# A change to a kernel

A Trainium2 kernel in raw Bass. Each change is traced through the code before it is run; then its result is given, and at the end why.

## The inputs

From the reference program:

~~~python
kernel_name = 'mk_conv_seq_d4_conv_nhwc768_r4_d43897'
~~~

The reference program's inputs, by name, type and shape:

~~~text
x: float32 [4, 16, 16, 192]
L0_conv_norm1_scale: float32 [192]
L0_conv_norm1_bias: float32 [192]
L0_conv_qkv_w: float32 [192, 576]
L0_conv_qkv_b: float32 [576]
L0_conv_rel_pos_h: float32 [27, 16]
L0_conv_rel_pos_w: float32 [27, 16]
L0_conv_proj_w: float32 [192, 192]
L0_conv_proj_b: float32 [192]
L0_conv_norm2_scale: float32 [192]
L0_conv_norm2_bias: float32 [192]
L0_conv_fc1_w: float32 [192, 768]
L0_conv_fc1_b: float32 [768]
L0_conv_fc2_w: float32 [768, 192]
L0_conv_fc2_b: float32 [192]
L1_conv_w1: float32 [8, 24, 24, 2]
L1_conv_b1: float32 [8, 24, 2]
L1_conv_w2: float32 [8, 24, 24, 2]
L1_conv_b2: float32 [8, 24, 2]
L2_conv_ln1_w: float32 [192]
L2_conv_ln1_b: float32 [192]
L2_conv_qkv_w: float32 [192, 576]
L2_conv_qkv_b: float32 [576]
L2_conv_proj_w: float32 [192, 192]
L2_conv_proj_b: float32 [192]
L2_conv_rel_pos_h: float32 [27, 16]
L2_conv_rel_pos_w: float32 [27, 16]
L2_conv_ln2_w: float32 [192]
L2_conv_ln2_b: float32 [192]
L2_conv_fc1_w: float32 [192, 768]
L2_conv_fc1_b: float32 [768]
L2_conv_fc2_w: float32 [768, 192]
L2_conv_fc2_b: float32 [192]
L3_conv_w1: float32 [2, 8, 24, 24]
L3_conv_b1: float32 [2, 8, 24]
L3_conv_w2: float32 [2, 8, 24, 24]
L3_conv_b2: float32 [2, 8, 24]
~~~

## The kernel

This version passes the check below. Parts that the changes do not touch are left out, as marked.

~~~python
from contextlib import ExitStack
import numpy as np
import concourse.bass as bass
from concourse import mybir
F32 = mybir.dt.float32
ALU = mybir.AluOpType
ACT = mybir.ActivationFunctionType
AX = mybir.AxisListType.X
IMAGES, SIDE, CH = 4, 16, 192
WIN = 14
EDGE = SIDE - WIN
PLACES = SIDE * SIDE
TOKENS = IMAGES * PLACES
TILES = TOKENS // 128
HALF = CH // 2
# ... lines 16 to 19 left out
HEADS, HD = 12, 16
SLOTS = HEADS // 4
GROUP = 2 * HD
# ... lines 23 to 25 left out
MAIN_KEYS = WIN * WIN
MAX_ROW, PAD_ROW, ONE_ROW = 2 * WIN, 2 * WIN + 1, GROUP - 1
# ... lines 28 to 33 left out
UNITS = 2 * SLOTS
PER_GROUP = 3
PAD_BLOCKS = UNITS * 4
BIG = 1e30
HALF_COLS = SIDE // 2 + 1
MODES = SIDE * HALF_COLS
# ... lines 40 to 45 left out
EPS = (1e-6, 1e-5)
# ... lines 47 to 49 left out
FOLD = HALF + 1
# ... lines 51 to 54 left out
VALUE_HALF = (0, 1, 0)
OTHER_HALF = [(n + HD) % GROUP for n in range(GROUP)]
# ... lines 57 to 62 left out
    for at in range(n):
# ... lines 64 to 77 left out
        for at, (b, r, w) in enumerate(real):
# ... lines 79 to 82 left out
def _edge_codes():
    asking, asked = np.zeros((32, 2, 2, EDGE_REAL), np.float32), np.zeros((32, 2, 2, EDGE_KEYS), np.float32)
    for kind in range(2):
        rows = HD * (1 - kind) + np.arange(WINDOWS)
        for e, real in enumerate(_edge_places()):
            for at, (b, r, w) in enumerate(real):
                one = rows[IMAGES + b % 2 if r >= WIN and w >= WIN else b]
                asking[one, kind, e, at] = 1.0
                asked[rows, kind, e, at] = -BIG
                asked[one, kind, e, at] = 0.0
# ... lines 93 to 104 stand in the diff
    return slice(at, at + QUART)
def _read(r):
    return slice(SHIFT * (1 - r), SHIFT * (1 - r) + QUART)
def _by_modes(table, left):
    out = np.zeros((128, 2 + IMAGES, PLACES))
    out[:, 0:2] = table[:, :FULL].transpose(1, 0, 2)
    for b, rows in enumerate(left):
        for (part, k), (sign, src) in rows.items():
# ... lines 113 to 115 left out
def constants():
# ... lines 117 to 131 left out
    inverse = _by_modes(np.fft.irfft2(spec, s=(SIDE, SIDE), norm="ortho").reshape(2, MODES, PLACES),
# ... lines 133 to 143 left out
    for half in range(2):
# ... lines 145 to 168 left out
def taken_out(j):
    who = PROJ[j][3]
    return who, sum(2 if p[:2] in (("c", 0), ("c", 2)) else 1 for p in PROJ[:j + 1] if p[3] == who)
def queries_out(j):
    who, count = taken_out(j)
    return who, count - 1
def produced(j):
    return sum(4 if p[0] in ("rel_h", "rel_w") else 1 for p in PROJ[:j + 1])
def job(kind, group, part):
# ... lines 178 to 190 stand in the diff
    return u // 2
def queries(b):
    return MAIN_KEYS if b < EDGES else EDGE_REAL
def key_tiles(b):
    return 2 if b < EDGES else PER_GROUP
def steps_of_group(n):
    return 2 * key_tiles(GROUPS[n][1])
# ... lines 198 to 202 left out
def quarter(steps, q):
    return range(-(-steps * q // 4), -(-steps * (q + 1) // 4))
# ... lines 205 to 211 left out
def edge_row(l, step):
    names = list(ROW_STEPS)
    return l * sum(ROW_STEPS.values()) + sum(ROW_STEPS[n] for n in names[:names.index(step) + 1])
def stats_taken(g):
    return 9 * g + 4
def means_taken(g):
    return 9 * g + 8
def variances_taken(g):
    return 9 * g + 9
def out_bank(b):
# ... lines 222 to 235 stand in the diff
    pass
def build(nc, t, out):
    ctx = ExitStack()
    with ctx:
        def sb(name, shape):
            return ctx.enter_context(nc.sbuf_tensor(name, shape, F32))
# ... lines 242 to 245 left out
        m.bank = [m.banks[:, i] for i in range(8)]
# ... lines 247 to 266 left out
        m.log = sb("log_of_sums", [128, 2, PER_GROUP * 128])
        m.recip = sb("recip", [128, 2, PER_GROUP * 128])
        m.inverse = sb("inverse_sums", [128, 2, PER_GROUP * 128])
        m.part = sb("divided_part", [128, 2, PER_GROUP * 128])
# ... lines 271 to 282 left out
        m.q, at = carve(att, 0, 128, SLOTS, TOKENS)
        m.r, at = carve(att, at, 128, SLOTS, TOKENS)
        m.k, at = carve(att, at, 128, 2, TOKENS)
        m.oT, _ = carve(att, at, 128, 2, TOKENS)
# ... lines 287 to 289 left out
        m.xf, at = carve(arena, 0, 128, 2, 2, IMAGES * MODES)
        m.o2, at = carve(arena, at, 128, 2, IMAGES, CH)
        m.o2_left, at = carve(arena, at, 128, CH)
        m.clip1, at = carve(arena, at, 128, 2, 2 * CH)
        m.o1, at = carve(arena, at, 128, 2, 2, IMAGES * MODES)
        m.mix, at = carve(arena, 0, 128, IMAGES, 2, 2, FOLD)
        m.ef, at = carve(arena, at, 128, 2, 2, 2, FOLD)
        m.hpart, at = carve(arena, at, 128, 2, 2 * MODES)
        m.z, at = carve(arena, at, 128, 2, IMAGES, MODES)
        m.an, at = carve(arena, at, 128, 2, IMAGES * MODES)
        m.ak, at = carve(arena, at, 128, 2, IMAGES * MODES)
        qflat = att
        m.o1n, at = carve(qflat, 0, 128, 2, 2, IMAGES * MODES)
        m.o2k, at = carve(qflat, at, 128, 2, IMAGES * MODES)
        m.s, at = carve(qflat, at, 128, 2, IMAGES * MODES)
        m.clip3, at = carve(qflat, at, 128, 2, IMAGES * MODES)
        m.hs, at = carve(qflat, at, 128, 2, IMAGES * MODES)
        m.hef, at = carve(qflat, at, 128, 2, 2, MODES)
        m.gb, at = carve(qflat, at, 128, 2, IMAGES, CH)
        m.gb_left, at = carve(qflat, at, 128, CH)
        m.folded, at = carve(qflat, at, 128, IMAGES, 2, 2, FOLD)
# ... lines 311 to 348 left out
        def attention_sems(l):
# ... lines 350 to 362 left out
            s.turned = [sem(f"turned{l}_{pair}") for pair in range(2)]
            s.probs, s.pv = sem(f"probs{l}"), sem(f"pv{l}")
            s.pv_out, s.inverted, s.weighed = sem(f"pv_out{l}"), sem(f"inverted{l}"), sem(f"weighed{l}")
            s.divided, s.inverses_moved = sem(f"divided{l}"), sem(f"inverses_moved{l}")
            return s
        A = [attention_sems(0), attention_sems(1)]
# ... lines 369 to 381 left out
        def inner(ap):
            return raster(ap)[:, :, 0:WIN, 0:WIN]
        def pieces(ap, e):
            wide = raster(ap)
            if e == 0:
                return wide[:, 0:2, :, WIN:SIDE], wide[:, 2:4, 0:WIN, WIN:SIDE]
            return wide[:, 0:2, WIN:SIDE, 0:WIN], wide[:, 2:4, WIN:SIDE, :]
        def in_pieces(ap, e):
            first = 2 * SIDE * EDGE if e == 0 else 2 * WIN * EDGE
            rows = (SIDE, WIN) if e == 0 else (EDGE, EDGE)
            return [ap[:, at].rearrange("k (b r w) -> k b r w", b=2, r=r) for at, r in zip((slice(0, first), slice(first, EDGE_REAL)), rows)]
# ... lines 393 to 409 left out
        def key_rows(b):
            return slice(0, 128 if b < EDGES else EDGE_KEYS)
        def values_of(n, j, tile):
            slot, b = GROUPS[n]
            at = 2 * b + tile
            if b == EDGES:
                slot, e = divmod(units(n)[tile], 2)
                at = TILES + e
            lo = V_BLOCK[slot] + GROUP * j
# ... lines 419 to 424 stand in the diff
        def v_values(tile, rows=slice(None)):
            wide = m.v[rows, tile, 0:SLOTS * V_STEP].rearrange("k (s n) -> k s n", s=SLOTS)
            return wide[:, :, 0:4 * GROUP].rearrange("k s (h c) -> k s h c", c=GROUP)[:, :, :, 0:HD]
        def channels(padded, b, tile, half):
# ... lines 429 to 439 left out
        def logged(g):
            return 4 * g + 1
# ... lines 442 to 445 left out
        def max_rows_of(n, block):
# ... lines 447 to 451 left out
            dst = m.r[MAX_ROW::GROUP, slot, PLACES * b:PLACES * (b + 1)].rearrange("j (a q) -> j a q", a=2)[:, :, lo:lo + 32]
# ... lines 453 to 455 left out
        def _(sp):
# ... lines 457 to 488 left out
            def move_edge_rows(s, b, piece):
                if piece >= 2 * EDGE:
                    src = 128 - EDGE * SIDE + SIDE * (piece - 2 * EDGE)
                    wide, at = (WIN, EDGE * WIN * b + WIN * (piece - 2 * EDGE)) if b < 2 else (EDGE * SIDE, 2 * EDGE * WIN + EDGE * SIDE * (b - 2))
                    to, of = m.v[at:at + wide, TILES + 1], m.v[src:src + wide, 2 * b + 1]
                else:
                    tile, col = divmod(piece, EDGE)
                    tall = SIDE if b < 2 else WIN
                    rows, at = min(tall - 8 * tile, 8), EDGE * (SIDE * min(b, 2) + WIN * max(b - 2, 0) + 8 * tile) + col
                    to = m.v[at:at + EDGE * (rows - 1) + 1:EDGE, TILES]
                    of = m.v[WIN + col:WIN + col + SIDE * (rows - 1) + 1:SIDE, 2 * b + tile]
                sp.dma_start(to, of).then_inc(s.v_moved, 16)
            for l in range(2):
# ... lines 502 to 521 left out
                for j in range(4):
                    sp.dma_start(m.k[GROUP * j:GROUP * j + HD, 1], m.k[GROUP * j + HD:GROUP * (j + 1), 1]).then_inc(s.k_moved, 16)
                if l == 0:
                    sp.wait_ge(v_ones_set, 3 + SLOTS)
# ... lines 526 to 549 left out
        def _(pool):
            pool.memset(m.v[:, TILES:TILES + 2, :], 0.0).then_inc(v_ones_set, 1)
            pool.wait_ge(v_ones_set, 1)
            for slot in range(SLOTS):
                pool.memset(v_part(slot, 1 - VALUE_HALF[slot]), 1.0).then_inc(v_ones_set, 1)
            pool.memset(m.v[:, 0:TILES, 8 * GROUP:2 * V_STEP], 0.0).then_inc(v_ones_set, 1)
            pool.memset(m.v[:, 0:TILES, 2 * V_STEP + 4 * GROUP:], 0.0).then_inc(v_ones_set, 1)
            pool.memset(m.edgeR[:, :, EDGE_REAL:], 0.0)
            def attention(l, x_ready):
                s, wl = A[l], w[l]
                pool.wait_ge(s.proj_in.dve, taken_out(job("rel_w", SIDE // 2 - 1, 0))[1])
                for e in range(2):
                    for slot in range(SLOTS):
                        for to, of in zip(in_pieces(m.edgeR[:, 2 * slot + e], e), pieces(m.r[:, slot], e)):
                            ins = pool.tensor_copy(to, of)
                    ins.then_inc(edge_rows, 1)
# ... lines 566 to 568 left out
                def edge(slot):
# ... lines 570 to 578 left out
                            pool.tensor_scalar(to, of, c["slot_cols"][:, SLOTS + slot:SLOTS + slot + 1], None, ALU.mult)
                    bias, own = wl["vecs"][:, 13 + slot:14 + slot], m.edgeK[:, 2 * slot:2 * slot + 2]
                    pool.tensor_copy(own[:, :, EDGE_REAL:], bias.unsqueeze(2).broadcast_to([128, 2, PADS])).then_inc(s.edge_inputs, 1)
                    pool.wait_ge(s.edge_inputs, edge_masked(slot))
                    pool.tensor_tensor(own, own, c["key_codes"][:, kind], ALU.add).then_inc(s.edge_inputs, 1)
                def shift_pads():
                    pool.wait_ge(edge_rows, edge_row(l, "largest"))
                    rel = m.edgeT[:, :, 0:2 * WIN].rearrange("k n (d i) -> k n d i", d=2)
                    for part, at in enumerate((slice(0, EDGE), slice(EDGE, WIN))):
                        least = m.padmax[:, :, :, part].unsqueeze(3).broadcast_to([128, PAD_BLOCKS, 2, at.stop - at.start])
                        pool.tensor_tensor(m.padexp[:, :, :, at], rel[:, :, :, at], least, ALU.subtract).then_inc(edge_rows, 1)
                def pad_rows():
# ... lines 591 to 598 stand in the diff
                    pool.wait_ge(s.inverses_moved, n + 1)
# ... lines 600 to 641 stand in the diff
                        b = n - 2
                        x_ready(pool, b)
                        pool.wait_ge(s.bias_scaled, 2)
                        pool.tensor_tensor(m.xb[:, b], m.x[:, b], wl["rows"][:, 0:1].broadcast_to([128, 2, CH]), ALU.add)\
                            .then_inc(s.bias_added, 1)
# ... lines 647 to 653 left out
            pool.tensor_scalar(f1.w1[:, 2], f1.w1[:, 1], -1.0, None, ALU.mult).then_inc(weights_mixed, 1)
            lower, upper = slice(0, 64), slice(64, 128)
            pool.tensor_tensor(f3.mix1[:, 0], f3.w[:, 0], f3.w[:, 1], ALU.add).then_inc(half_set, 1)
# ... lines 657 to 662 left out
            pool.tensor_scalar(imag, imag, -1.0, None, ALU.mult).then_inc(weights_mixed, 1)
# ... lines 664 to 666 left out
            pool.tensor_tensor(f3.mix_nk[upper], f3.pairs[upper, 0], f3.pairs[upper, 1], ALU.add).then_inc(half_set, 1)
            pool.wait_ge(half_set, 6)
            pool.tensor_tensor(f3.mix_k[lower], f3.pairs[lower, 0], f3.pairs[lower, 1], ALU.add).then_inc(half_set, 1)
            pool.wait_ge(half_set, 7)
            for mixed in (f3.mix1, f3.mix_k, f3.mix_diag, f3.mix_nk):
                pool.tensor_scalar(mixed[:], mixed[:], 0.5, None, ALU.mult).then_inc(weights_mixed, 1)
            pool.wait_ge(weights_mixed, 6)
            pool.wait_ge(ident_loaded, 16)
            pool.tensor_tensor(f3.mix_diag[:], f3.mix_diag[:], c["ident"][:, :].unsqueeze(1).broadcast_to([128, 2, 128]), ALU.add).then_inc(weights_mixed, 1)
            for n, side in enumerate((-LAMBDA, LAMBDA)):
                pool.tensor_scalar(f3.bounds[:, n], f3.b[:, 6:8], -1.0, side, ALU.mult, ALU.add).then_inc(weights_mixed, 1)
            attention(1, lambda eng, b: eng.wait_ge(S1.inv.dve, b + 1))
        @block.tensor
        def _(pe):
# ... lines 681 to 692 left out
            def out_project(s, wl, b):
                pe.wait_ge(s.weighed, attended(OUT_AT[b] - 1))
                for tile in range(2):
                    for part in range(2):
                        at = PLACES * b + 128 * tile
                        last = mm(m.bank[out_bank(b)][:, CH * tile:CH * (tile + 1)], m.oT[:, part, at:at + 128], wl["proj"][:, part],
                                  start=part == 0, stop=part == 1)
                last.then_inc(s.out_proj.pe, 1)
# ... lines 701 to 706 left out
            def project(l):
                s, wl = A[l], w[l]
                for short, jobs in ((False, range(CHUNKS)), (True, range(CHUNKS)), (False, range(CHUNKS, 2 * CHUNKS)), (True, range(CHUNKS, 2 * CHUNKS))):
                    if short and 0 in jobs:
                        turn_norm(s.ln[0], 0, 1)
                    for j in jobs:
# ... lines 713 to 715 left out
                        if kind == "c":
# ... lines 717 to 720 left out
                            ins = mm(bank[:, :], wl["qkv"][rows, half, 128 * g:128 * (g + 1)], m.yT[rows, half, 512 * part:512 * (part + 1)],
# ... lines 722 to 757 left out
            def score(l, h, steps):
# ... lines 759 to 777 left out
                for step in steps:
                    with_rel = step % 2
                    for j in heads:
# ... lines 781 to 795 left out
                        ins = mm(o, asking, asked, start=not with_rel, stop=bool(with_rel))
                        if step == steps_of(h) - 1:
                            ins.then_inc(s.scores, 1)
            def steps_of(h):
                return steps_of_group(h // 2) if in_pairs(h) else 2
            def turn(l, n, pair, steps):
                s = A[l]
                slot, b = GROUPS[n]
                heads = range(4) if pair is None else range(2 * pair, 2 * pair + 2)
                cols = queries(b)
                if 0 in steps:
                    if n == 0:
                        pe.wait_ge(s.bias_scaled, 2)
                    elif pair == 0:
                        pe.wait_ge(s.probs, 4 * n - 2)
                    else:
                        pe.wait_ge(s.probs, 4 * n)
                    if n >= 2:
                        pe.wait_ge(s.pv_out, min(n - 1, N_GROUPS - 4))
                    at, landed = max_landed(n)
                    pe.wait_ge(s.max_rows[at], landed)
                for step in steps:
                    tile, with_rel = divmod(step, 2)
                    for j in heads:
                        last = mm(m.bank[4 + j][key_rows(b), cols * tile:cols * (tile + 1)], keys_of(n, j, tile)[with_rel],
                                  queries_of(n, j, tile)[with_rel], start=not with_rel, stop=bool(with_rel))
                        if step == steps_of_group(n) - 1:
                            last.then_inc(s.turned[j // 2], 1)
            def weigh(l, n):
                s = A[l]
                slot, b = GROUPS[n]
                if weighed_in(n) == 4:
                    pe.wait_ge(s.probs, 4 * (n + 1) + 1)
                else:
                    pe.wait_ge(s.probs, 4 * (n + 1))
                    pe.wait_ge(s.max, 2 * N_GROUPS - 1 if weighed_in(n) == 0 else 2 * N_GROUPS)
                cols = queries(b)
                if b == EDGES:
                    pe.wait_ge(s.v_moved, 16 * EDGE_ROWS)
                for tile in range(key_tiles(b)):
                    out_at = slice(0, cols) if b < EDGES else slice(128 * tile, 128 * tile + cols)
                    for j in range(4):
                        last = mm(m.bank[weighed_in(n)][row(j), out_at], values_of(n, j, tile),
                                  m.probsT[key_rows(b), n % P_RING, j, cols * tile:cols * (tile + 1)],
                                  start=b == EDGES or tile == 0, stop=b == EDGES or tile == 1)
                        if tile == key_tiles(b) - 1:
                            last.then_inc(s.pv, 1)
            def attention(l):
                s, wl = A[l], w[l]
# ... lines 845 to 862 left out
                for part in range(2):
                    last = mm(m.bank[2][:, 0:CH], wl["vecs"][:, 16 + part:17 + part].broadcast_to([128, 128]), wl["proj"][:, part],
                              start=part == 0, stop=part == 1)
                last.then_inc(s.out_proj.pe, 1)
                score(l, 2 * FIRST, range(steps_of(2 * FIRST)))
# ... lines 868 to 896 stand in the diff
                    if not short:
                        if j in (0, HID_TILES):
                            pe.wait_ge(s.ln[1].act, g + 1)
                            pe.wait_ge(s.ln[1].dve, g + 1)
                        if j == 0:
                            pe.wait_ge(s.out_proj.dve, 2)
                        elif j >= 8:
                            pe.wait_ge(s.fc1.act, j - 7)
                    rows, half = rest_rows(j) if short else slice(0, 128), (j + short) % 2
                    ins = mm(m.bank[j % 8][:, :], wl["fc1"][rows, half, 128 * hid:128 * (hid + 1)], m.yT[rows, half, 512 * g:512 * (g + 1)],
                             start=not short, stop=short)
                    if short:
                        ins.then_inc(s.fc1.pe, 1)
# ... lines 910 to 924 left out
            def spectral1():
# ... lines 926 to 969 left out
                def inverse(b):
# ... lines 971 to 973 left out
                            last = mm(m.bank[4 + b][:, CH * tile:CH * (tile + 1)], c["inverse"][:, row, 128 * tile:128 * (tile + 1)], o2,
                                      start=n == 0, stop=n == 2)
# ... lines 976 to 1078 left out
        def _(act):
            run = nc.scalar.activation
            def load_table(func, at=0):
                run(m.spare[:, at:at + 1], m.spare[:, 3:4], func)
            def root(ln, g):
                act.wait_ge(ln.stats, variances_taken(g))
                own = slice(4 * g, 4 * g + 4)
                run(m.std[:, own], m.var[:, own], ACT.Ln).then_inc(ln.std, 1)
                act.wait_ge(ln.std, logged(g))
                run(m.rstd[:, own], m.std[:, own], ACT.Exp, scale=-0.5).then_inc(ln.std, 1)
                if shared(ln, g):
                    act.wait_ge(ln.rstd, g + 1)
                    for i in (4 * g + 2, 4 * g + 3):
                        run(m.xn[:, i], m.x[:, i // 2, i % 2], ACT.Identity, scale=m.rstd[:, i:i + 1], bias=m.shift[:, i:i + 1]).then_inc(ln.std, 1)
            def take_norm(wl, ln, bank0, col, g):
                act.wait_ge(ln.pe, 2 * g + 1)
                run(m.yT[:, 0, 512 * g:512 * (g + 1)], m.bank[bank0 + 2 * g][:, :], ACT.Identity,
                    scale=wl["vecs"][:, col:col + 1], bias=wl["vecs"][:, col + 2:col + 3]).then_inc(ln.act, 1)
            def attention(l):
                s, wl = A[l], w[l]
# ... lines 1099 to 1105 left out
                for j, (kind, g, part, who) in enumerate(PROJ):
# ... lines 1107 to 1110 left out
                    if kind == "c":
                        for slot in range(2):
                            cols = slice(512 * part, 512 * (part + 1))
                            by = c["slot_cols"][:, slot:slot + 1], m.q_bias[:, l, slot:slot + 1]
                            ins = run(m.q[:, slot, cols], bank[:, :], ACT.Identity, scale=by[0], bias=by[1])
                        ins.then_inc(s.proj_in.act, 1)
                        for slot in range(2):
                            by = c["slot_cols"][:, slot:slot + 1], m.q_bias[:, l, slot:slot + 1]
                            ins = run(by_columns(m.qw[:, slot, cols]), bank[:, :].rearrange("k (b r w) -> k b w r", b=2, r=SIDE), ACT.Identity,
                                      scale=by[0], bias=by[1])
                    elif kind == "rel_h":
                        ins = run(m.r[:, :, :].rearrange("k s (b r w) -> k r (s b) w", b=IMAGES, r=SIDE)[:, 2 * g:2 * g + 2],
                                  bank[:, 0:2 * 192].rearrange("k (r n w) -> k r n w", r=2, w=SIDE), ACT.Identity, bias=c["slot_cols"][:, 2 * SLOTS:2 * SLOTS + 1])
                    elif kind == "v":
                        for tile in range(2):
                            ins = run(v_values(2 * g + tile), bank[:, CH * tile:CH * (tile + 1)].rearrange("k (s h c) -> k s h c", s=SLOTS, c=HD), ACT.Copy)
                    ins.then_inc(s.proj_in.act, 1)
                def take_weighed(n):
# ... lines 1129 to 1154 stand in the diff
                    act.dma_start(*max_rows_of(0, block)).then_inc(s.max_rows[0], 16)
                for n, (slot, b) in enumerate(GROUPS):
                    cols, keys = key_tiles(b) * queries(b), key_rows(b)
                    for pair in range(2):
                        act.wait_ge(s.turned[pair], 2 * (n + 1))
                        if pair == 0 and n >= P_RING:
                            act.wait_ge(s.pv, 4 * (n - P_RING + 1))
# ... lines 1162 to 1179 stand in the diff
                root(s.ln[1], 1)
                load_table(ACT.Gelu)
                for j in range(2 * HID_TILES):
                    g, hid = divmod(j, HID_TILES)
                    if j == 3:
                        take_norm(wl, s.ln[1], 4, 9, 1)
                    act.wait_ge(s.fc1.pe, j + 1)
                    run(m.hidT[:, hid, 512 * g:512 * (g + 1)], m.bank[j % 8][:, :], ACT.Gelu, bias=wl["cols"][:, hid:hid + 1])\
                        .then_inc(s.fc1.act, 1)
            def spectral1():
                for j in range(0, 8, 2):
# ... lines 1191 to 1195 left out
                    run(left, src[:, :, FULL:MODES], ACT.Copy, scale=1.0 / SIDE).then_inc(S1.fwd.act, 1)
                for j in range(0, 8, 2):
# ... lines 1198 to 1200 left out
                    run(m.o1[:, half, 0, cols], m.bank[4 + j % 4][:, 0:cols.stop - cols.start], ACT.Relu,
                        bias=f1.b1[:, 2 * half:2 * half + 1]).then_inc(S1.mlp1.act, 1)
            def spectral3():
# ... lines 1204 to 1209 left out
                run(m.hpart[0:FOLD, 0, :], m.bank[0][0:FOLD, 0:2 * MODES], ACT.Copy).then_inc(S3.fwd.act, 1)
# ... lines 1211 to 1214 left out
                for g in range(2):
                    act.wait_ge(S3.chan.pe, 2 * g + 1)
                    run(m.ak[:, 0, 2 * MODES * g:2 * MODES * (g + 1)], m.bank[4 + 2 * g][:, 0:2 * MODES], ACT.Copy).then_inc(S3.chan.act, 1)
                for j in range(0, 8, 2):
                    half, g = j // 4, j // 2 % 2
                    act.wait_ge(S3.mlp1.pe, j + 1)
                    run(m.o1n[:, half, 0, 2 * MODES * g:2 * MODES * (g + 1)], m.bank[j % 4][:, 0:2 * MODES], ACT.Relu,
                        bias=f3.b[:, 2 * half:2 * half + 1]).then_inc(S3.mlp1.act, 1)
                for j in range(4):
                    half, g = divmod(j, 2)
                    act.wait_ge(S3.o2k.pe, j + 1)
                    run(m.o2k[:, half, 2 * MODES * g:2 * MODES * (g + 1)], m.bank[4 + j][:, 0:2 * MODES], ACT.Identity,
                        bias=f3.b[:, 4 + half:5 + half]).then_inc(S3.o2k.act, 1)
                even, odd = slice(0, HALF), slice(1, FOLD)
                def unfold(mix):
                    act.wait_ge(S3.back.pe, 3 + mix)
                    for part in range(2):
                        dst, src = m.gb[:, part, 2 * mix], m.bank[6 + mix][:, FOLD * part:FOLD * (part + 1)]
                        run(dst[:, 0:HALF], src[:, even], ACT.Copy)
                        ins = run(dst[:, HALF:CH], src[:, odd], ACT.Copy, scale=-1.0 if part else 1.0)
                    ins.then_inc(S3.back.act, 1)
                act.wait_ge(S3.back.pe, 1)
                run(m.hpart[:, 0, 0:2 * FOLD], m.bank[4][:, 0:2 * FOLD], ACT.Copy).then_inc(S3.back.act, 1)
# ... lines 1238 to 1240 left out
                run(m.gb_left[:, HALF:CH], m.bank[0][:, odd], ACT.Identity, scale=f3.b[:, 8:9], bias=f3.b[:, 9:10]).then_inc(S3.back.act, 1)
# ... lines 1242 to 1244 left out
            act.dma_start(c["slot_cols"][:], t["slot_cols"]).then_inc(columns_loaded, 16)
# ... lines 1246 to 1248 left out
            spectral1()
            attention(1)
            spectral3()
        @block.vector
        def _(dve):
# ... lines 1254 to 1260 stand in the diff
                        dve.wait_ge(A[0].loaded["vecs"], 16 * 2)
                    dve.tensor_scalar(m.yT[:, 1, 512 * g:512 * (g + 1)], m.bank[bank0 + 2 * g + 1][:, :],
                                      wl["vecs"][:, col + 1:col + 2], wl["vecs"][:, col + 3:col + 4], ALU.mult, ALU.add).then_inc(ln.dve, 1)
                for g in range(2):
                    for b in (2 * g, 2 * g + 1):
                        if b == IMAGES - (2 if first else 1):
                            take_norm(0)
                        if b >= taken:
                            x_ready(b)
                            take_stats(ln, b)
                    dve.wait_ge(ln.stats, stats_taken(g))
                    for i in range(4 * g, 4 * g + 4):
                        dve.bn_aggr(m.meanvar[:, i], m.stats[:, i]).then_inc(ln.stats, 1)
                    dve.wait_ge(ln.stats, means_taken(g))
                    dve.tensor_scalar(m.var[:, 4 * g:4 * g + 4], m.meanvar[:, 4 * g:4 * g + 4, 1], eps, None, ALU.add).then_inc(ln.stats, 1)
                    dve.wait_ge(ln.std, rooted(g))
# ... lines 1277 to 1284 stand in the diff
                    if g == 0 and behind:
                        behind()
                take_norm(1)
            def attention(l, x_ready, meanwhile=None):
                s, wl = A[l], w[l]
                def first_input(b):
                    x_ready(b)
                    if b == 2:
                        dve.wait_ge(s.loaded["vecs"], 16 * 2)
                        dve.wait_ge(columns_loaded, 16)
                        dve.tensor_tensor(m.q_bias[:, l], wl["vecs"][:, 4:7], c["slot_cols"][:, 0:SLOTS], ALU.mult).then_inc(s.bias_scaled, 1)
                        dve.wait_ge(s.bias_scaled, 1)
                def add_output(b):
                    dve.wait_ge(s.out_proj.pe, b + 2)
                    dve.wait_ge(s.bias_added, b + 1)
                    dve.tensor_tensor(m.x[:, b], m.bank[out_bank(b)][:, 0:2 * CH].rearrange("k (t c) -> k t c", t=2), m.xb[:, b], ALU.add)\
                       .then_inc(s.out_proj.dve, 1)
                    dve.wait_ge(s.out_proj.dve, b + 1)
                normalise(wl, s.ln[0], first_input, EPS[l], 0, 0, behind=meanwhile, first=l == 0)
                def take_job(j):
# ... lines 1305 to 1307 left out
                    if kind == "c":
                        cols = slice(512 * part, 512 * (part + 1))
                        if g == 2:
                            by = c["slot_cols"][:, 2:3], m.q_bias[:, l, 2:3]
                            dve.tensor_scalar(m.q[:, 2, cols], bank[:, :], *by, ALU.mult, ALU.add).then_inc(s.proj_in.dve, 1)
                            dve.tensor_scalar(by_columns(m.qw[:, 2, cols]), bank[:, :].rearrange("k (b r w) -> k b w r", b=2, r=SIDE), *by,
                                              ALU.mult, ALU.add)
                        ins = dve.tensor_scalar(m.k[:, g - 1, cols], bank[:, :], wl["vecs"][:, 6 + g:7 + g], None, ALU.add)
                    else:
# ... lines 1317 to 1319 left out
                        ins = dve.tensor_tensor(at, bank[:, 0:2 * 192].rearrange("k (w n) -> k w n", w=2), at, ALU.add)
                    ins.then_inc(s.proj_in.dve, 1)
                def take_max(h):
                    n, part = divmod(h, 2)
                    slot, b = GROUPS[n]
                    at = m.negmax[:, n % 2]
                    dve.wait_ge(s.scores, scored(h))
                    if not in_pairs(h):
                        dve.tensor_reduce(at[:, 0:8].rearrange("k (j a) -> k a j", a=2)[:, part], m.banks[:, 4 * part:4 * part + 4, 0:MAIN_KEYS],
                                          AX, ALU.max, negate=True).then_inc(s.max, 1)
                    else:
                        rows, keys = (slice(0, 128), MAIN_KEYS) if b < EDGES else (slice(0, EDGE_REAL), EDGE_KEYS)
                        tiles = key_tiles(b)
                        dve.tensor_reduce(at[rows, 2 * tiles * part:2 * tiles * (part + 1)].rearrange("k (j a) -> k j a", a=tiles),
                                          m.banks[rows, 2 * part:2 * part + 2, 0:tiles * keys].rearrange("k j (a n) -> k j a n", a=tiles),
                                          AX, ALU.max, negate=True).then_inc(s.max, 1)
                    if part == 0:
                        return
                    if n >= M_RING:
                        ring, landed = max_landed(n - M_RING)
                        dve.wait_ge(s.max_rows[ring], landed)
                    if l == 0 and n == 0:
                        dve.wait_ge(ones_set, 2)
                    dve.wait_ge(s.max, h + 1)
                    dve.transpose(m.negmaxT[:, n % M_RING], at).then_inc(s.maxT, 1)
                def move_inverses(n):
                    ring = n % 2
# ... lines 1347 to 1354 stand in the diff
                def take_pad_max():
                    dve.wait_ge(edge_rows, edge_row(l, "turned"))
                    rel = m.edgeT[:, :, 0:2 * WIN].rearrange("k n (d i) -> k n d i", d=2)
                    for part, at in enumerate((slice(0, EDGE), slice(EDGE, WIN))):
                        dve.tensor_reduce(m.padmax[:, :, :, part], rel[:, :, :, at], AX, ALU.max).then_inc(edge_rows, 1)
                def sum_pads():
                    dve.wait_ge(edge_rows, edge_row(l, "raised"))
                    for part, at in enumerate((slice(0, EDGE), slice(EDGE, WIN))):
                        dve.tensor_reduce(m.padsum[:, :, :, part], m.padexp[:, :, :, at], AX, ALU.add).then_inc(edge_rows, 1)
                def log_pads():
                    dve.wait_ge(edge_rows, edge_row(l, "logged"))
                    dve.scalar_tensor_tensor(m.padlog[:], m.padmax[:], 4.0, m.padlog[:], ALU.mult, ALU.add).then_inc(edge_rows, 1)
# ... lines 1367 to 1369 left out
                for j, (kind, g, part, who) in enumerate(PROJ):
                    if who == "dve":
                        take_job(j)
                for h in range(2 * FIRST):
                    take_max(h)
                dve.wait_ge(s.out_proj.pe, 1)
                dve.wait_ge(s.loaded["rows"], 16)
# ... lines 1377 to 1403 stand in the diff
                    dve.tensor_tensor(m.x[:, b], m.bank[4 + b][:, 0:2 * CH].rearrange("k (t c) -> k t c", t=2), m.xb[:, b], ALU.add)\
                       .then_inc(s.fc2.dve, 1)
                    if l == 1:
                        fold(b)
            def spectral1():
                for j in range(1, 8, 2):
# ... lines 1410 to 1414 left out
                    dve.tensor_scalar(left, src[:, :, FULL:MODES], 1.0 / SIDE, None, ALU.mult).then_inc(S1.fwd.dve, 1)
                for j in range(1, 8, 2):
# ... lines 1417 to 1419 left out
                    dve.tensor_scalar(m.o1[:, half, 1, cols], m.bank[4 + j % 4][:, 0:cols.stop - cols.start],
                                      f1.b1[:, 2 * half + 1:2 * half + 2], 0.0, ALU.add, ALU.max).then_inc(S1.mlp1.dve, 1)
# ... lines 1422 to 1440 left out
            def fold(b):
# ... lines 1442 to 1445 left out
                dve.tensor_tensor(m.folded[:, b, :, 0, 1:HALF], near, far, ALU.add).then_inc(S3.folded, 1)
                dve.tensor_tensor(m.folded[:, b, :, 1, 1:HALF], near, far, ALU.subtract).then_inc(S3.folded, 1)
                dve.tensor_copy(m.folded[:, b, :, 0, 0::HALF], m.x[:, b, :, 0::CH - 1]).then_inc(S3.folded, 1)
            def spectral3():
# ... lines 1450 to 1452 left out
                dve.tensor_tensor(m.ef[:], m.folded[:, 0:2], m.folded[:, 2:4], ALU.add).then_inc(S3.ef, 1)
                dve.wait_ge(S3.ef, 1)
                dve.tensor_tensor(m.mix[:, 0], m.ef[:, 0], m.ef[:, 1], ALU.add).then_inc(S3.mixed, 1)
# ... lines 1456 to 1535 left out
def _pair(blocks, half, r, at=0):
# ... lines 1537 to 1550 left out
        for at, v in ((0, g(s1)), (2, g(b1)), (9, g(s2)), (11, g(b2))):
# ... lines 1552 to 1555 left out
        for at, v in zip((4, 7, 6), chunks(qb, kb)):
            vecs[:, at] = v[0]
        vecs[:, 5], vecs[:, 8] = vecs[:, 4], vecs[:, 6]
        for slot in range(SLOTS):
# ... lines 1560 to 1587 left out
    for half, r in both:
# ... lines 1589 to 1618 left out
~~~

## The check

Each version is built for the chip and then run in the instruction-level simulator with its race detector on. The run must end, and the outputs must be finite and agree with the reference within bounds. A version can fail by a data race, a semaphore race, a deadlock, NaN or inf, wrong values, a read of memory that it has not written, or a refusal by the build. The simulator fills memory that was never written with NaN and refuses most reads of bytes that still belong to an earlier tile. The race detector takes semaphore waits and drains, with what follows from them, as order. Queue order serves between TensorE's matmuls and transposes, except in the row-tile case below; on another engine it does not order a compute instruction's write after an earlier compute instruction's read, whatever the distance. It also counts as data races, when nothing orders them, two engines on one PSUM bank and 32-partition quadrant, reads included; two matmuls from different row tiles of one tiling mode into one bank and quadrant; and two Pool instructions in which different Q7 cores both read or both write the same 16 partitions, the cores being counted from each operand's start partition. A wait on an engine's compute instruction covers its earlier compute instructions. Most reads of SBUF or PSUM bytes last written under another tensor's name are refused, padding included.

## Change 1, to the kernel above

~~~diff
--- before.py
+++ after.py
@@ -93,12 +93,14 @@
             asked[rows[:IMAGES], kind, e, EDGE_REAL + 1 - e] = -BIG
     return np.tile(asking, (4, 1, 1, 1)), np.tile(asked, (4, 1, 1, 1))
 def _slot_columns():
-    out = np.zeros((GROUP, 2 * SLOTS + 1), np.float32)
+    out = np.zeros((GROUP, 2 * SLOTS + 3), np.float32)
     for slot in range(SLOTS):
         rows = slice(HD, GROUP) if slot == 1 else slice(0, HD)
         out[rows, slot] = HD ** -0.5
         out[rows, SLOTS + slot] = 1.0
     out[ONE_ROW, 2 * SLOTS] = 1.0
+    for half in range(2):
+        out[HD * half:HD * (half + 1), 2 * SLOTS + 1 + half] = -BIG
     return np.tile(out, (4, 1))
 def _group(half, r):
     at = HALF * half + QUART * r
@@ -178,13 +180,13 @@
     return [p[:3] for p in PROJ].index((kind, group, part))
 EDGES = IMAGES
 GROUPS = [(slot, b) for slot in range(2) for b in range(IMAGES)]
-GROUPS += [(third, EDGES) for third in range(UNITS // PER_GROUP)]
-GROUPS += [(SLOTS - 1, b) for b in range(IMAGES)]
+GROUPS += [(SLOTS - 1, 0)] + [(third, EDGES) for third in range(UNITS // PER_GROUP)]
+GROUPS += [(SLOTS - 1, b) for b in range(1, IMAGES)]
 N_GROUPS = len(GROUPS)
 AHEAD = 2
 P_RING = 2
 M_RING = 3
-OUT_AT = {b: GROUPS.index((SLOTS - 1, b)) + 1 for b in range(IMAGES)}
+OUT_AT = {b: 1 + max(GROUPS.index((SLOTS - 1, b)), N_GROUPS - IMAGES) for b in range(IMAGES)}
 def units(n):
     return range(PER_GROUP * GROUPS[n][0], PER_GROUP * (GROUPS[n][0] + 1))
 def unit_slot(u):
@@ -222,14 +224,18 @@
     return b if b < 2 else 4 + b
 def weighed_in(n):
     return {N_GROUPS - 4: 0, N_GROUPS - 3: 2, N_GROUPS - 2: 3, N_GROUPS - 1: 7}.get(n, 4)
+def has_score(n):
+    return n + AHEAD < N_GROUPS
 def last_scored(n):
     return n + AHEAD + 1 == N_GROUPS
+def logged(n):
+    return 2 * n + 1
 def inverted(n):
-    return n + 1
+    return 2 * n + 2
 def attended(n):
     return n + 1
 def divided(n):
-    return sum((1, 2, 0)[slot] if b < EDGES else 2 for slot, b in GROUPS[:n]) + 1
+    return sum(slot == 1 or b == EDGES for slot, b in GROUPS[:n]) + 1
 def max_landed(n):
     return n % M_RING, 16 * 4 * (n // M_RING + 1)
 class Named:
@@ -419,6 +425,15 @@
             return m.v[key_rows(b), at, lo:lo + GROUP]
         def by_units(ap):
             return ap.rearrange("k (u q) -> k u q", u=PER_GROUP)[:, :, 0:EDGE_REAL]
+        def in_parts(ap, n):
+            if GROUPS[n][1] == EDGES:
+                return by_units(ap[:, 0:PER_GROUP * 128])
+            return ap[:, 0:MAIN_KEYS].rearrange("k (a q) -> k a q", a=1)
+        def value_parts(n):
+            if GROUPS[n][1] < EDGES:
+                return [(VALUE_HALF[GROUPS[n][0]], slice(0, 1))]
+            own = [[at for at, u in enumerate(units(n)) if VALUE_HALF[unit_slot(u)] == half] for half in range(2)]
+            return [(half, slice(at[0], at[-1] + 1)) for half, at in enumerate(own)]
         def v_part(slot, half, tiles=slice(None), rows=slice(None)):
             heads = m.v[rows, tiles, V_BLOCK[slot]:V_BLOCK[slot] + 4 * GROUP].rearrange("k t (h c) -> k t h c", c=GROUP)
             return heads[:, :, :, HD * half:HD * (half + 1)]
@@ -591,8 +606,6 @@
                     pool.wait_ge(edge_rows, edge_row(l, "scaled"))
                     for n, (part_h, part_w) in enumerate(((0, 1), (1, 0), (1, 1))):
                         pool.tensor_tensor(m.edgeT[:, :, PAD_ROW + n], m.padlog[:, :, 0, part_h], m.padlog[:, :, 1, part_w], ALU.add).then_inc(edge_rows, 1)
-                def masked(slot):
-                    return c["slot_cols"][:, SLOTS + slot:SLOTS + slot + 1]
                 def divide(n):
                     slot, b = GROUPS[n]
                     ring = n % 2
@@ -600,42 +613,38 @@
                     if b == EDGES:
                         divide_edges(n, ring)
                         return
-                    dst, shape = inner(m.oT[:, slot // 2])[:, b], lambda ap: ap[:, 0:MAIN_KEYS].rearrange("k (r w) -> k r w", r=WIN)
-                    o, part = shape(m.o[:, ring]), shape(m.part[:, ring])
-                    if slot == 2:
-                        pool.tensor_tensor(dst, o, shape(m.inverse[:, ring]), ALU.mult).then_inc(s.weighed, 1)
+                    to, shape = inner(m.oT[:, slot // 2])[:, b], lambda ap: ap[:, 0:MAIN_KEYS].rearrange("k (r w) -> k r w", r=WIN)
+                    o, part, inverse = shape(m.o[:, ring]), shape(m.part[:, ring]), shape(m.inverse[:, ring])
+                    if slot != 1:
+                        pool.tensor_tensor(to, o, inverse, ALU.mult).then_inc(s.weighed, 1)
                         return
-                    pool.tensor_tensor(part, o, shape(m.inverse[:, ring]), ALU.mult).then_inc(s.divided, 1)
+                    pool.tensor_tensor(part, o, inverse, ALU.mult).then_inc(s.divided, 1)
                     pool.wait_ge(s.divided, divided(n))
-                    if slot == 0:
-                        pool.tensor_scalar(dst, part, masked(slot), None, ALU.mult).then_inc(s.weighed, 1)
-                        return
-                    pool.tensor_scalar(part, part, masked(slot), None, ALU.mult).then_inc(s.divided, 1)
-                    pool.wait_ge(s.divided, divided(n) + 1)
-                    pool.tensor_tensor(dst, dst, part, ALU.add).then_inc(s.weighed, 1)
+                    pool.tensor_tensor(to, to, part, ALU.add).then_inc(s.weighed, 1)
                 def divide_edges(n, ring):
                     o, part, inverse = by_units(m.o[:, ring]), by_units(m.part[:, ring]), by_units(m.inverse[:, ring])
-                    pool.tensor_tensor(part, o, inverse, ALU.mult).then_inc(s.divided, 1)
-                    pool.wait_ge(s.divided, divided(n))
                     for at, u in enumerate(units(n)):
                         slot, e = divmod(u, 2)
                         if slot == 1:
-                            ins = pool.tensor_scalar(part[:, at], part[:, at], masked(slot), None, ALU.mult)
+                            added = at, e
+                            pool.tensor_tensor(part[:, at], o[:, at], inverse[:, at], ALU.mult)
                             continue
-                        for to, of in zip(pieces(m.oT[:, slot // 2], e), in_pieces(part[:, at], e)):
-                            ins = pool.tensor_scalar(to, of, masked(slot), None, ALU.mult)
+                        for to, of, by in zip(pieces(m.oT[:, slot // 2], e), in_pieces(o[:, at], e), in_pieces(inverse[:, at], e)):
+                            ins = pool.tensor_tensor(to, of, by, ALU.mult)
                     ins.then_inc(s.divided, 1)
-                    pool.wait_ge(s.divided, divided(n) + 1)
-                    at, u = [(at, u) for at, u in enumerate(units(n)) if unit_slot(u) == 1][0]
-                    for to, of in zip(pieces(m.oT[:, 0], u % 2), in_pieces(part[:, at], u % 2)):
+                    pool.wait_ge(s.divided, divided(n))
+                    at, e = added
+                    for to, of in zip(pieces(m.oT[:, 0], e), in_pieces(part[:, at], e)):
                         ins = pool.tensor_tensor(to, to, of, ALU.add)
                     ins.then_inc(s.weighed, 1)
                 edge(0)
-                shift_pads()
                 edge(1)
-                pad_rows()
                 for n in range(N_GROUPS):
                     divide(n)
+                    if n == 0:
+                        shift_pads()
+                    elif n == 3:
+                        pad_rows()
                     if n == 1:
                         edge(2)
                     elif 2 <= n < 2 + IMAGES:
@@ -868,29 +877,27 @@
                 pe.wait_ge(v_ones_set, 1 + SLOTS)
                 wait_for(pe, s.proj_in, *taken_out(job("v", IMAGES - 1, 0)))
                 for n in range(N_GROUPS):
-                    if n + AHEAD < N_GROUPS:
-                        h = 2 * (n + AHEAD) + 1
-                        for q in range(4):
-                            turn(l, n, 0, quarter(steps_of_group(n), q))
-                            score(l, h, quarter(steps_of(h), q))
-                        for q in range(4):
-                            turn(l, n, 1, quarter(steps_of_group(n), q))
-                            if n + AHEAD + 1 < N_GROUPS:
-                                score(l, h + 1, quarter(steps_of(h + 1), q))
-                            if q == (3 if last_scored(n) else 1) and n > 0:
-                                weigh(l, n - 1)
-                    else:
+                    if not has_score(n):
                         turn(l, n, None, range(steps_of_group(n)))
                         weigh(l, n - 1)
-                    for b in range(2):
-                        if n == OUT_AT[b] + 1:
-                            if b == 0:
-                                pe.wait_ge(s.pv_out, N_GROUPS - 3)
-                            out_project(s, wl, b)
+                        continue
+                    h = 2 * (n + AHEAD) + 1
+                    for q in range(4):
+                        turn(l, n, 0, quarter(steps_of_group(n), q))
+                        score(l, h, quarter(steps_of(h), q))
+                    for q in range(4):
+                        turn(l, n, 1, quarter(steps_of_group(n), q))
+                        if n + AHEAD + 1 < N_GROUPS:
+                            score(l, h + 1, quarter(steps_of(h + 1), q))
+                        if q == (3 if last_scored(n) else 1) and n > 0:
+                            weigh(l, n - 1)
+                pe.wait_ge(s.pv_out, N_GROUPS - 3)
+                out_project(s, wl, 0)
                 weigh(l, N_GROUPS - 1)
+                out_project(s, wl, 1)
                 out_project(s, wl, 2)
+                pe.wait_ge(s.pv_out, N_GROUPS)
                 turn_norm(s.ln[1], 4, 0)
-                pe.wait_ge(s.pv_out, N_GROUPS)
                 out_project(s, wl, IMAGES - 1)
                 def fc1(j, short):
                     g, hid = divmod(j, HID_TILES)
@@ -1129,26 +1136,21 @@
                     act.wait_ge(s.pv, 4 * (n + 1))
                     if n >= 2:
                         act.wait_ge(s.weighed, attended(n - 2))
-                    to, of, log = m.o[:, n % 2], m.bank[weighed_in(n)], m.log[:, n % 2]
-                    slot, b = GROUPS[n]
-                    if b < EDGES:
-                        run(to[:, 0:MAIN_KEYS], of[:, 0:MAIN_KEYS], ACT.Copy)
-                        take_logs(log[:, 0:MAIN_KEYS], of[:, 0:MAIN_KEYS], VALUE_HALF[slot]).then_inc(s.pv_out, 1)
-                        return
-                    run(by_units(to), by_units(of[:, 0:PER_GROUP * 128]), ACT.Copy)
-                    for half in range(2):
-                        own = [at for at, u in enumerate(units(n)) if VALUE_HALF[unit_slot(u)] == half]
-                        at = slice(own[0], own[-1] + 1)
-                        ins = take_logs(by_units(log)[:, at], by_units(of[:, 0:PER_GROUP * 128])[:, at], half)
-                    ins.then_inc(s.pv_out, 1)
-                def take_logs(to, sums, half):
-                    return run(to, sums, ACT.Ln, scale=c["slot_cols"][:, SLOTS + 1 - half:SLOTS + 2 - half], bias=c["slot_cols"][:, SLOTS + half:SLOTS + half + 1])
+                    run(in_parts(m.o[:, n % 2], n), in_parts(m.bank[weighed_in(n)], n), ACT.Copy).then_inc(s.pv_out, 1)
+                def take_logs(n):
+                    act.wait_ge(s.pv_out, n + 1)
+                    for half, at in value_parts(n):
+                        ins = run(in_parts(m.log[:, n % 2], n)[:, at], in_parts(m.o[:, n % 2], n)[:, at], ACT.Ln,
+                                  scale=c["slot_cols"][:, SLOTS + 1 - half:SLOTS + 2 - half], bias=c["slot_cols"][:, SLOTS + half:SLOTS + half + 1])
+                    ins.then_inc(s.inverted, 1)
                 def invert(n):
-                    act.wait_ge(s.pv_out, n + 1)
+                    act.wait_ge(s.inverted, logged(n))
                     if n >= 2:
                         act.wait_ge(s.inverses_moved, n - 1)
-                    at = (lambda ap: ap[:, 0:MAIN_KEYS]) if GROUPS[n][1] < EDGES else by_units
-                    run(at(m.recip[:, n % 2]), at(m.log[:, n % 2]), ACT.Exp, scale=-1.0).then_inc(s.inverted, 1)
+                    for half, at in value_parts(n):
+                        ins = run(in_parts(m.recip[:, n % 2], n)[:, at], in_parts(m.log[:, n % 2], n)[:, at], ACT.Exp, scale=-1.0,
+                                  bias=c["slot_cols"][:, 2 * SLOTS + 1 + half:2 * SLOTS + 2 + half])
+                    ins.then_inc(s.inverted, 1)
                 act.wait_ge(s.maxT, 1)
                 act.wait_ge(edge_rows, edge_row(l, "right_copied"))
                 for block in range(2):
@@ -1162,18 +1164,21 @@
                         for j in (2 * pair, 2 * pair + 1):
                             run(m.probsT[keys, n % P_RING, j, 0:cols], m.bank[4 + j][keys, 0:cols], ACT.Exp).then_inc(s.probs, 1)
                             if n > 0 and j == 2 and not last_scored(n):
-                                invert(n - 1)
+                                take_logs(n - 1)
                         if n > 0 and pair == last_scored(n):
                             take_weighed(n - 1)
-                            if pair == 1:
-                                invert(n - 1)
-                    if n == 1:
+                    if n > 0:
+                        if last_scored(n):
+                            take_logs(n - 1)
+                        invert(n - 1)
+                    if n == 3:
                         act.wait_ge(edge_rows, edge_row(l, "shifted"))
                         run(m.padexp[:], m.padexp[:], ACT.Exp, scale=4.0).then_inc(edge_rows, 1)
-                    elif n == 2:
+                    elif n == 4:
                         act.wait_ge(edge_rows, edge_row(l, "summed"))
                         run(m.padlog[:], m.padsum[:], ACT.Ln).then_inc(edge_rows, 1)
                 take_weighed(N_GROUPS - 1)
+                take_logs(N_GROUPS - 1)
                 invert(N_GROUPS - 1)
                 root(s.ln[1], 0)
                 take_norm(wl, s.ln[1], 4, 9, 0)
@@ -1254,7 +1259,7 @@
             def take_stats(ln, b):
                 for tile in range(2):
                     dve.bn_stats(m.stats[:, 2 * b + tile], m.x[:, b, tile]).then_inc(ln.stats, 1)
-            def normalise(wl, ln, x_ready, eps, bank0, col, taken=0, between=None, behind=None, first=False):
+            def normalise(wl, ln, x_ready, eps, bank0, col, taken=0, behind=None, first=False):
                 def take_norm(g):
                     dve.wait_ge(ln.pe, 2 * g + 2)
                     if first and g == 0:
@@ -1277,8 +1282,6 @@
                     if shared(ln, g):
                         own = slice(4 * g + 2, 4 * g + 4)
                         dve.scalar_tensor_tensor(m.shift[:, own], m.meanvar[:, own, 0], -1.0, m.rstd[:, own], ALU.mult, ALU.mult).then_inc(ln.rstd, 1)
-                    if g == 0 and between:
-                        between()
                     for i in range(4 * g, 4 * g + (2 if shared(ln, g) else 4)):
                         dve.tensor_scalar(m.xn[:, i], m.x[:, i // 2, i % 2], m.meanvar[:, i, 0:1], m.rstd[:, i:i + 1],
                                           ALU.subtract, ALU.mult).then_inc(ln.done, 1)
@@ -1347,8 +1350,7 @@
                     dve.wait_ge(s.inverted, inverted(n))
                     if n >= 2:
                         dve.wait_ge(s.weighed, attended(n - 2))
-                    at = (lambda ap: ap[:, 0:MAIN_KEYS]) if GROUPS[n][1] < EDGES else by_units
-                    dve.stream_shuffle(at(m.inverse[:, ring]), at(m.recip[:, ring]), OTHER_HALF).then_inc(s.inverses_moved, 1)
+                    dve.stream_shuffle(in_parts(m.inverse[:, ring], n), in_parts(m.recip[:, ring], n), OTHER_HALF).then_inc(s.inverses_moved, 1)
                 def turn_rows():
                     dve.wait_ge(edge_rows, edge_row(l, "low_copied"))
                     dve.transpose(m.edgeT[:].rearrange("k n c -> k (n c)"), m.edgeR[:].rearrange("k u q -> k (u q)")).then_inc(edge_rows, 1)
@@ -1377,27 +1379,30 @@
                 dve.tensor_tensor(wl["rows"][:, 0], m.bank[2][:, 0:CH], wl["rows"][:, 0], ALU.add).then_inc(s.bias_scaled, 1)
                 take_max(2 * FIRST)
                 for n in range(N_GROUPS):
-                    if n == 4:
+                    if has_score(n):
+                        take_max(2 * (n + AHEAD) + 1)
+                    if 2 <= n <= N_GROUPS - 2:
+                        move_inverses(n - 2)
+                    if n == 6:
                         turn_rows_back()
-                    if n + AHEAD < N_GROUPS:
-                        take_max(2 * (n + AHEAD) + 1)
-                        if n == 0:
-                            turn_rows()
-                            take_pad_max()
-                        elif n == 2:
-                            sum_pads()
-                        elif n == 3:
-                            log_pads()
-                        if n >= 2:
-                            move_inverses(n - 2)
                     if n + AHEAD + 1 < N_GROUPS:
                         take_max(2 * (n + AHEAD + 1))
-                    else:
+                    if n == 1:
+                        turn_rows()
+                    elif n == 2:
+                        take_pad_max()
+                    elif n == 4:
+                        sum_pads()
+                    elif n == 5:
+                        log_pads()
+                    if not has_score(n):
                         move_inverses(n - 1)
-                    if n > OUT_AT[0]:
-                        add_output(n - OUT_AT[0] - 1)
-                        take_stats(s.ln[1], n - OUT_AT[0] - 1)
-                normalise(wl, s.ln[1], add_output, EPS[l], 4, 9, taken=2, between=lambda: move_inverses(N_GROUPS - 1))
+                for b in range(2):
+                    add_output(b)
+                    take_stats(s.ln[1], b)
+                    if b == 0:
+                        move_inverses(N_GROUPS - 1)
+                normalise(wl, s.ln[1], add_output, EPS[l], 4, 9, taken=2)
                 for b in range(IMAGES):
                     dve.wait_ge(s.fc2.pe, b + 1)
                     dve.wait_ge(s.bias_added, IMAGES + b + 1)
~~~

### Trace

1. The hunks in order.
 - `_slot_columns`: the table grows from 7 to 9 columns; columns 7 and 8 hold -BIG on the lower or upper 16 rows of each head.
 - `GROUPS`, `OUT_AT`: the (2,0) group moves ahead of the two edge groups.
 - New `has_score`, `logged`; `inverted` becomes 2n+2; `divided` gets a new count.
 - New `in_parts`, `value_parts`.
 - Pool: `masked` is removed, and `divide` and `divide_edges` drop the mask multiplies. `shift_pads` and `pad_rows` move after divides 0 and 3.
 - TensorE: the group loop is reshaped; `out_project` 0 and 1 move to the tail, and so does a `pv_out` wait.
 - ScalarE: `take_weighed` only copies; `take_logs` reads `m.o`; `invert` gains a bias.
 - VectorE: `between` is removed; pad work, `move_inverses` and `add_output` are re-placed.

2. Group numbers. 0-3 are (0,b), 4-7 are (1,b), 8 is (2,0), 9 is (0,EDGES), 10 is (1,EDGES), and 11-13 are (2,1..3). `N_GROUPS` is 14. `OUT_AT` gives 1+max(8,10)=11, then 12, 13, 14. So `out_project(0)` waits for `weighed` 11, which covers groups 8, 9 and 10. Output 0 has all its parts.

3. Is bank 0 free for group 10, now an edge group? `weigh(10)` waits for `s.max` 27, meaning h=0..26. The last score, h=27, is part 1 and its maximum reads banks 2 and 3. Bank 0's last reader is h=26, which is covered. Later, `out_project(0)` waits for `pv_out` 11, the copy of group 10. Closed. For turns, `min(n-1, 10)` covers the last bank 4 weighing, group 9.

4. The new values. For half 0, Ln gives 0 on value rows and log(sum) on the other 16. Exp then adds -1e30 on the value rows (column 7), giving 0, and leaves 1/sum on the sum rows. The shuffle swaps halves: value rows get 1/sum and sum rows get 0. Thus `o * inverse` is already masked. For half 1, column 8 mirrors this. Slot 1 adds upper rows onto lower rows without overlap. Bias as a `[128,1]` operand is a form the Trainium skill gives for ScalarE (ScalarE: Activation LUTs). The values are right.

5. ScalarE order. `take_logs(n)` waits for `pv_out` n+1, the copy that wrote `m.o`. Its increment takes `s.inverted` to 2n+1, and `invert` waits for exactly that before reading `m.log`, then raises it to 2n+2. Does `take_weighed(n)` overwrite `m.o` while the logs of n-2 still read? It waits for `weighed` n-1, which follows Pool's wait on `inverses_moved`, VectorE's wait on 2(n-2)+2, and the log wait. Ordered. `m.log` is covered by the same chain, and `m.recip` by the `inverses_moved` n-1 wait.

6. Inverse moves. Trips n=2..12 move 0..10; trips 12 and 13 also move 11 and 12; the tail moves 13. Each comes once and in order. At n=12, move 11 waits for `weighed` 10, which is `divide(9)`, and that needs move 9 from trip 11. No cycle there.

7. Pad work. VectorE turns rows at trip 1 and takes maxima at trip 2 after moving inverse 0. Pool does `divide(0)` and then shifts. ScalarE raises at trip 3, VectorE sums at 4, ScalarE logs at 4, and VectorE scales at 5 after moving inverse 3. Pool does `divide(3)` and then `pad_rows`. VectorE trip 6 moves inverse 4, whose `weighed` wait of 3 is met by `divide(2)`, and then calls `turn_rows_back`. Each producer comes before its consumer. The order inside the left-out score lines is not visible.

8. Main-group divide. For slot 1, n=4, `divided(4)` is 0+1=1. The multiply into `part` increments to 1, the wait follows, and then `to + part` runs. The wait covers that multiply and group 0's earlier write of `to`. Groups 5, 6, 7 use 2, 3, 4. Group 8 has slot 2 and makes no `divided` increment. Then `divided(9)`=5 and `divided(10)`=6; the counts agree with one increment per edge group.

9. Edge divide, which instruction carries the increment? For group 10 the units are 3, 4, 5. Unit 3 is slot 1, so `pool.tensor_tensor(part[:, at], o[:, at], inverse[:, at], ALU.mult)` is issued first. Units 4 and 5 then assign `ins`, and `ins.then_inc(s.divided, 1)` sits on the last of those. The wait for 6 covers the part write.

10. For group 9 the units are 0, 1, 2, and `divmod(2, 2)` is (1, 0). Units 0 and 1 write pieces of `m.oT[:, 0]`, leaving `ins` at the second piece of unit 1. Unit 2 then sets `added = 2, 0`, issues the multiply into `part[:, 2]` with no assignment to `ins`, and executes `continue`. After the loop, `ins.then_inc(s.divided, 1)` attaches to unit 1's instruction, which stands before the multiply in the queue.

11. Does `pool.wait_ge(s.divided, 5)` order that multiply? Its increment comes from an earlier instruction, and a wait on a compute instruction covers it and its engine's compute instructions before it, not the later multiply. The next instructions are `pool.tensor_tensor(to, to, of, ALU.add)` with `of` taken from `in_pieces(part[:, 2], 0)`, the very columns the multiply writes. Between them stands no other wait or drain. The old block assigned `ins` for the slot 1 unit too and had a second wait.

12. Could Pool queue order serve? The check takes queue order between TensorE's matmuls and transposes, except in the row-tile case, and not between these two Pool compute instructions. Each core does work on its own partitions, but this is a read after a write with no semaphore or drain between. The finding is an unordered pair on `divided_part`, ring 1, unit 2, in both layers.

13. The tail, briefly. `out_project` 0, 1, 2, 3 uses banks 0, 1, 6, 7, with `pv_out` 14 waited for before `turn_norm` in bank 4 and output 3 in bank 7. `add_output(0)` precedes move 13, and neither `out_project(0)` nor `out_project(1)` needs that move. No hang appears.

14. Weighing. Values, banks, counts and progress hold on the printed lines. The one fault is group 9's add reading `part[:, 2]` behind a wait whose increment precedes the multiply that writes it. It is present on every schedule as a missing order, so the race detector is expected to stop the version there.

Verdict before the run: it fails with a data race (chance of passing: 5 in 100).

### Result

The version deadlocked.

~~~text
DeadlockException: Deadlock detected!
simulate(): machine quiescent with 56 timeline(s) still parked — deadlock:
  core 0 I-1036: parked on SemWait { wait: SyncWait { sync_type: semaphore, id: 158, ant_name: Some("probs0"), wait_mode: sem_ge_imm, wait_value: Some(13), wait_reg: None }, receive_overhead_ns: 29 }
  core 0 I-142: parked on SemWait { wait: SyncWait { sync_type: semaphore, id: 152, ant_name: Some("maxT0"), wait_mode: sem_ge_imm, wait_value: Some(7), wait_reg: None }, receive_overhead_ns: 0 }
  core 0 I-3212: parked on SemWait { wait: SyncWait { sync_type: semaphore, id: 161, ant_name: Some("inverted0"), wait_mode: sem_ge_imm, wait_value: Some(5), wait_reg: None }, receive_overhead_ns: 8 }
[cut]
~~~

## Trying a fix

The part of the message before its cut shows `inverted0` awaited at 5. The change adds a module-level `logged(n)`, `2 * n + 1`, but `build` already defines `def logged(g)`, `4 * g + 1`, and `invert` sees that one. `invert(0)` passes at 1; in trip 2 `invert(1)` asks 5, while ScalarE has raised the count to 3. ScalarE never reaches trip 3's first Exp, so `weigh(2)` waits for `probs0` 13; `maxT0` 7, group 6, likely stalls behind. Step 5 took the intended value. The repair needs an unshadowed name; renaming the new function spares `root`, which needs the old one. Steps 10 and 11 also hold: group 9's multiply follows the instruction that raises `divided`, so it must become `ins`.

~~~diff
--- before.py
+++ after.py
@@ -229,5 +229,5 @@
 def last_scored(n):
     return n + AHEAD + 1 == N_GROUPS
-def logged(n):
+def logs_taken(n):
     return 2 * n + 1
 def inverted(n):
@@ -628,5 +628,5 @@
                         if slot == 1:
                             added = at, e
-                            pool.tensor_tensor(part[:, at], o[:, at], inverse[:, at], ALU.mult)
+                            ins = pool.tensor_tensor(part[:, at], o[:, at], inverse[:, at], ALU.mult)
                             continue
                         for to, of, by in zip(pieces(m.oT[:, slot // 2], e), in_pieces(o[:, at], e), in_pieces(inverse[:, at], e)):
@@ -1145,5 +1145,5 @@
                     ins.then_inc(s.inverted, 1)
                 def invert(n):
-                    act.wait_ge(s.inverted, logged(n))
+                    act.wait_ge(s.inverted, logs_taken(n))
                     if n >= 2:
                         act.wait_ge(s.inverses_moved, n - 1)
~~~

With 2n+1, `invert(1)` waits for 3, which `take_logs(1)` supplies, and every later group follows the same pattern. In group 9 `ins` becomes the multiply, the last instruction before the wait; in group 10 unit 5 still overwrites `ins`, so both keep one `divided` increment. No space or count changes. The remaining risk is a fault past trip 2 that the deadlock hid, above all in pad or score lines that are left out. Chance of passing: 83 in 100.

The patched version passed the check.

The pass confirms the two renamed lines and the new `ins =` together; neither was run alone, and nothing ran on a chip. The rename cures the wait without added order and keeps the whole change. The `ins =` line moves group 9's increment onto the multiply, which already stood last before the wait, so the add waits for its producer; no run showed that race before.

## Why change 1 failed

The deciding rule is Python's, seen in the code: a nested function takes a name from the enclosing function before the module. Before the change `invert` waited on `s.pv_out` with plain arithmetic, so no helper could be captured. A chip would wait for ever too (not run). For the second fault the rule is the check's: a wait on a compute instruction covers it and its engine's earlier compute instructions, not later ones.

The trace in hindsight. Step 5 went wrong at "`invert` waits for exactly that". It took the body of the new `logged` without resolving which definition the call reaches. The printed `def logged(g):` in `build`, used by `act.wait_ge(ln.std, logged(g))`, would have shown the clash; n=0 hides it, since both bodies give 1. The "progress hold" of step 14 falls with it. So does the "No hang appears" of step 13: in the tail `invert(N_GROUPS - 1)` would ask 53, where `take_logs` brings the count to 27; the failing run never got that far.

Steps 10 to 12 found a second gap, an add with no wait on its producer, and the patched version closes it. The failing run could not show it, because ScalarE stops long before group 9. With the shadowed wait beside it, step 14 was wrong to call it "The one fault" and to say that counts hold, and the verdict named the wrong failure; the race itself was never reached by a run.

To carry over. When a change adds a module-level helper that code nested in a builder function calls, search the enclosing scopes for the same name, and evaluate each wait with the definition that is really reached, at the second trip as well as the first.
